# A change to a kernel

A Trainium2 kernel in Tile for eight cores. Each change is traced through the code before it is run; then its result is given, and at the end why.

## The inputs

From the reference program:

~~~python
kernel_name = 'mk_prb_d1_jaxref_r4_e89807'
_drawn_inputs = setup_float32
def setup_float32(seed: int=0):
    np.random.seed(seed)
    _w = jnp.asarray
    def _L0_attn_setup():
        import jax, jax.numpy as jnp
        import numpy as np
        B, T, D, H, R = (1, 1024, 256, 16, 64)
        HD = D // H
        STD = 0.02
        def _low_rank_proj(x, a, b):
            mid = jnp.einsum('btd,hdr->bhtr', x, a)
            return jnp.einsum('bhtr,hrd->bhtd', mid, b)
        key = jax.random.key(0)
        ks = jax.random.split(key, 8)
        return {'hidden_states': jax.random.normal(ks[0], (B, T, D), jnp.float32), 'q_a': STD * jax.random.normal(ks[1], (H, D, R), jnp.float32), 'q_b': STD * jax.random.normal(ks[2], (H, R, HD), jnp.float32), 'k_a': STD * jax.random.normal(ks[3], (H, D, R), jnp.float32), 'k_b': STD * jax.random.normal(ks[4], (H, R, HD), jnp.float32), 'v_w': STD * jax.random.normal(ks[5], (D, D), jnp.float32), 'v_b': jnp.zeros((D,), jnp.float32), 'o_w': STD * jax.random.normal(ks[6], (D, D), jnp.float32), 'o_b': jnp.zeros((D,), jnp.float32)}
    _L0_attn_in = _L0_attn_setup()
    def _L0_ffn_setup():
        import jax, jax.numpy as jnp
        import numpy as np
        N_EXPERT_CAPACITY = 2
        key = jax.random.key(0)
        k1, k2, k3, k4 = jax.random.split(key, 4)
        B, S, D, E, F = (8, 256, 256, 8, 512)
        x = jax.random.normal(k1, (B, S, D), dtype=jnp.float32)
        choice_w = jax.random.uniform(k2, (E, D), dtype=jnp.float32, minval=-1.0, maxval=1.0) * (1.0 / np.sqrt(D))
        w1 = jax.random.uniform(k3, (E, D, F), dtype=jnp.float32, minval=-1.0, maxval=1.0) * (1.0 / np.sqrt(D))
        w2 = jax.random.uniform(k4, (E, F, D), dtype=jnp.float32, minval=-1.0, maxval=1.0) * (1.0 / np.sqrt(F))
        return {'x': x, 'choice_w': choice_w, 'w1': w1, 'w2': w2}
    _L0_ffn_in = _L0_ffn_setup()
    _d = {'L0_attn_hidden_states': _L0_attn_in['hidden_states'], 'L0_attn_q_a': _L0_attn_in['q_a'], 'L0_attn_q_b': _L0_attn_in['q_b'], 'L0_attn_k_a': _L0_attn_in['k_a'], 'L0_attn_k_b': _L0_attn_in['k_b'], 'L0_attn_v_w': _L0_attn_in['v_w'], 'L0_attn_v_b': _L0_attn_in['v_b'], 'L0_attn_o_w': _L0_attn_in['o_w'], 'L0_attn_o_b': _L0_attn_in['o_b'], 'L0_ffn_choice_w': _L0_ffn_in['choice_w'], 'L0_ffn_w1': _L0_ffn_in['w1'], 'L0_ffn_w2': _L0_ffn_in['w2']}
    _x0 = _d['L0_attn_hidden_states']
    _d['L0_attn_hidden_states'] = jax.random.normal(jax.random.fold_in(jax.random.key(0), 1), (16, 512, 256), dtype=_x0.dtype)
    del _x0
    return _d
def setup_float32(seed=0):
    import zlib
    import numpy as np
    out = dict(_drawn_inputs(seed))
    spreads = {'L0_attn_v_b': (0.0, 0.292), 'L0_attn_o_b': (0.0, 0.1)}
    factors = {'L0_attn_q_a': 8.0,
     'L0_attn_q_b': 8.0,
     'L0_attn_k_a': 8.0,
     'L0_attn_k_b': 8.0,
     'L0_attn_v_w': 4.8}
    for name, (base, spread) in spreads.items():
        noise = np.random.default_rng([zlib.crc32(name.encode()), seed]).standard_normal(out[name].shape)
        drawn = base * np.exp(spread * noise) if base else spread * noise
        out[name] = jnp.asarray(drawn.astype(out[name].dtype))
    for name, factor in factors.items():
        out[name] = (out[name] * factor).astype(out[name].dtype)
    return out
def setup_inputs():
    return {k: jnp.asarray(v).astype(jnp.bfloat16) for k, v in setup_float32(0).items()}
~~~

## The kernel

This version passes the check below.

~~~python
from concourse.libnrt import PhysicalAddress
from concourse.replica_groups import get_dma_mask_from_physical, logical_to_physical_core_id
from contextlib import ExitStack
from itertools import chain
import concourse.bass as bass
import concourse.tile as tile
from concourse import mybir
from concourse.masks import make_identity
F32 = mybir.dt.float32
BF = mybir.dt.bfloat16
I32 = mybir.dt.int32
U16 = mybir.dt.uint16
ACT = mybir.ActivationFunctionType
ALU = mybir.AluOpType
AX = mybir.AxisListType
CORES = ("core_a", "core_b", "hbm")
SHIFT = 26.0
def input_shard_spec():
    return {"L0_attn_hidden_states": (CORES, None, None)}
def kernel(tc, ins, outs):
    nc = tc.nc
    V, A, G, PE, SY = nc.vector, nc.scalar, nc.gpsimd, nc.tensor, nc.sync
    x = ins["L0_attn_hidden_states"]
    out = outs[0]
    NB = 2
    with (
        tc.sbuf_pool(name="cst", bufs=1) as cst,
        tc.sbuf_pool(name="wrk", bufs=2) as wrk,
        tc.sbuf_pool(name="ptp", bufs=12) as ptp,
        tc.psum_pool(name="psc", bufs=2) as psc,
        tc.psum_pool(name="psm", bufs=2) as psm,
        tc.psum_pool(name="psy", bufs=1) as psy,
        tc.tile_pool(name="drm", bufs=1, space=bass.MemoryType.DRAM) as drm,
    ):
        def sb(shape, dt, name):
            return cst.tile(shape, dt, name=name)
        early_cm = tc.sbuf_pool(name="early", bufs=1)
        early = early_cm.__enter__()
        def eb(shape, dt, name):
            return early.tile(shape, dt, name=name)
        def mps(shape, dt, name="mps"):
            return psm.tile(shape, dt, name=name, tag="mps")
        epst = sb([128, 1], F32, "epst")
        V.memset(epst[:], 1e-5)
        warm = sb([128, 1], F32, "warm")
        A.activation(warm[:], epst[:], ACT.Sqrt)
        x_sb = sb([128, 8, 256], BF, "x_sb")
        aT = {(nm, g): eb([128, 1, 1024], BF, f"aT{nm}{g}") for nm in "kq" for g in range(2)}
        def load_aT(q, nm, g):
            src = ins[f"L0_attn_{nm}_a"][:, :, :].flatten().rearrange("(m c) -> m c", c=128)
            q.dma_start_transpose(out=aT[nm, g][:], in_=src[1024 * g : 1024 * g + 1024, :])
        def load_b(q, nm, t_, g):
            src = ins[f"L0_attn_{nm}_b"][:, :, :].rearrange("h r e -> r h e")
            for hh in range(2):
                q.dma_start(out=t_[64 * hh : 64 * hh + 64, 8 * g : 8 * g + 8, hh], in_=src[:, 8 * g : 8 * g + 8])
        qb = eb([128, 16, 2, 16], BF, "qb")
        kb = eb([128, 16, 2, 16], BF, "kb")
        G.memset(kb[:], 0.0)
        G.memset(qb[:], 0.0)
        vw = eb([128, 2, 256], BF, "vw")
        owT = sb([128, 2, 256], BF, "owT")
        cw = eb([8, 256], BF, "cw")
        vb = sb([128, 2], BF, "vb")
        ob = sb([128, 256], BF, "ob")
        w1 = sb([128, 8, 2, 512], BF, "w1")
        w2 = sb([128, 8, 4, 256], BF, "w2")
        xv = x[:, :, :].rearrange("b (t p) d -> p (b t) d", p=128)
        SY.dma_start(out=x_sb[:, 0:2], in_=xv[:, 0:2])
        SY.dma_start(out=x_sb[:, 2:4], in_=xv[:, 2:4])
        load_aT(SY, "k", 0)
        load_aT(SY, "q", 0)
        load_b(A, "k", kb, 0)
        load_b(A, "q", qb, 0)
        SY.dma_start(out=x_sb[:, 4:8], in_=xv[:, 4:8])
        SY.dma_start(out=cw[:], in_=ins["L0_ffn_choice_w"][:, :])
        SY.dma_start(out=vw[:], in_=ins["L0_attn_v_w"][:, :].rearrange("(a p) i -> p a i", p=128))
        xT = eb([128, 2, 1024], BF, "xT")
        for b in range(NB):
            SY.dma_start_transpose(out=xT[:, :, 512 * b : 512 * b + 512], in_=x[b])
        load_b(SY, "k", kb, 1)
        load_aT(SY, "k", 1)
        load_b(SY, "q", qb, 1)
        load_aT(SY, "q", 1)
        SY.dma_start_transpose(out=owT[:], in_=ins["L0_attn_o_w"][:, :])
        with nc.allow_non_contiguous_dma(reason="512-byte bias vector"):
            SY.dma_start(out=vb[:], in_=ins["L0_attn_v_b"][:].rearrange("(a p) -> p a", p=128))
        SY.dma_start(out=ob[:], in_=ins["L0_attn_o_b"][:].partition_broadcast(128))
        for e in range(8):
            SY.dma_start(out=w1[:, e], in_=ins["L0_ffn_w1"][e].rearrange("(p h) f -> p h f", h=2))
        SY.dma_start(out=w2[:, 0:4], in_=ins["L0_ffn_w2"][0:4].rearrange("e (a p) d -> p e a d", p=128))
        SY.dma_start(out=w2[:, 4:8], in_=ins["L0_ffn_w2"][4:8].rearrange("e (a p) d -> p e a d", p=128))
        ip_i = sb([128, 1], I32, "ip_i")
        G.iota(ip_i[:], pattern=[[0, 1]], base=0, channel_multiplier=1)
        f_i = eb([128, 32], I32, "f_i")
        G.iota(f_i[:], pattern=[[1, 32]], base=0, channel_multiplier=0)
        wz = eb([128, 512], BF, "wz")
        V.memset(wz[:], 0.0)
        ident = sb([128, 128], BF, "ident")
        make_identity(nc, ident[:])
        tmp_i3 = sb([128, 1], I32, "tmp_i3")
        head4 = sb([128, 1], F32, "head4")
        mask4 = sb([128, 4], F32, "mask4")
        shb = sb([128, 1], F32, "shb")
        G.memset(shb[:], -SHIFT)
        mhalf = sb([128, 1], F32, "mhalf")
        G.memset(mhalf[:], -0.5)
        vpad = sb([128, NB * 4, 16, 32], BF, "vpad")
        identf = sb([128, 128], F32, "identf")
        make_identity(nc, identf[:])
        ones = sb([128, 128], BF, "ones")
        G.memset(ones[:], 1.0)
        oneh = sb([128, 2, 32], BF, "oneh")
        G.memset(oneh[:], 0.0)
        iota_p = sb([128, 1], F32, "iota_p")
        tmp_i2 = sb([128, 1], I32, "tmp_i2")
        c1 = sb([128, 1], F32, "c1")
        same8 = eb([128, 32], F32, "same8")
        NIT = 8
        cstep = sb([128, NIT], F32, "cstep")
        row_i = eb([128, 128, 8], I32, "row_i")
        iotaE = sb([128, 128, 8], BF, "iotaE")
        bd_i = eb([128, 128], I32, "bd_i")
        G.iota(bd_i[:], pattern=[[1, 128]], base=128, channel_multiplier=-1)
        rep16 = sb([128, 128], BF, "rep16")
        cc_i = eb([128, 8], I32, "cc_i")
        G.iota(cc_i[:], pattern=[[1, 8]], base=0, channel_multiplier=0)
        s4 = eb([128, 2], I32, "s4")
        s4f = eb([128, 2], F32, "s4f")
        maskc = sb([128, 8], F32, "maskc")
        gt = sb([128, 8, 16, 2], BF, "gt")
        G.memset(gt[:], 0.0)
        tk_i = eb([128, 4], I32, "tk_i")
        G.iota(tk_i[:], pattern=[[128, 4]], base=-256, channel_multiplier=1)
        q8 = eb([128, 1], I32, "q8")
        q8f = eb([128, 1], F32, "q8f")
        st = sb([128, 8, 6], F32, "st")
        mv = sb([128, 8, 2], F32, "mv")
        rstd = sb([128, 8], F32, "rstd")
        xn = sb([128, 8, 256], BF, "xn")
        va = sb([128, 8], F32, "va")
        sq = sb([128, 8], F32, "sq")
        def stats(t0, n):
            for i in range(t0, t0 + n):
                V.bn_stats(st[:, i], x_sb[:, i])
                if i > t0:
                    V.bn_aggr(mv[:, i - 1], st[:, i - 1])
            V.bn_aggr(mv[:, t0 + n - 1], st[:, t0 + n - 1])
        def norm(i):
            V.tensor_scalar(xn[:, i], x_sb[:, i], mv[:, i, 0:1], rstd[:, i : i + 1], ALU.subtract, ALU.mult)
        def dsl(ap2, H):
            return ap2.rearrange("p (m h) -> p h m", h=2)[:, H]
        xnT = sb([128, 2, 1024], BF, "xnT")
        WT = {}
        def w_fold(nm, g, tag, eng, wp=None):
            b_ = kb if nm == "k" else qb
            split = wp is not None
            if not split:
                wp = psy.tile([128, 8, 2, 16], F32, name="wp", tag=tag)
            for h in range(8):
                PE.matmul(
                    wp[:, h],
                    lhsT=aT[nm, g][:, 0, 128 * h : 128 * h + 128],
                    rhs=b_[:, 8 * g + h],
                    start=True, stop=True,
                )
            if not split:
                w_out(nm, g, eng, wp)
        def w_out(nm, g, eng, wp):
            w_ = sb([128, 2, 8, 16], BF, f"W{nm}{g}")
            src = wp[:].rearrange("p h a e -> p a h e")
            if eng is A:
                A.copy(w_[:], src)
            else:
                V.tensor_copy(w_[:], src)
            for H in range(2):
                WT[nm, g, H] = w_[:, H].rearrange("p h e -> p (h e)")
        qT = sb([128, 2, 1024], BF, "qT")
        kM = sb([128, 4, 2, 1024], BF, "kM")
        MORD = (0, 2, 1, 3)
        vT = sb([128, 2, 256], BF, "vT")
        def lps(shape, dt):
            return psy.tile(shape, dt, name="lps", tag="L")
        cwT = sb([128, 2, 8], BF, "cwT")
        sew = sb([128, 8], F32, "sew")
        lg = eb([128, 8, 8], F32, "lg")
        t1 = eb([128, 8, 8], F32, "t1")
        m8 = sb([128, 8], F32, "m8")
        s8 = sb([128, 8], F32, "s8")
        prob = eb([128, 8, 8], F32, "prob")
        prep = eb([128, 4, 16, 8], F32, "prep")
        VV = eb([128, 512], F32, "VV")
        lo = sb([128, 1], F32, "lo")
        thr = sb([128, 1], F32, "thr")
        cnt = sb([128, 1], F32, "cnt")
        cnt32 = eb([128, 32], F32, "cnt32")
        junk32 = eb([128, 32], F32, "junk32")
        npz = sb([128, 1], F32, "npz")
        junk = eb([128, 512], BF, "junk")
        msk = eb([128, 512], F32, "msk")
        cum = eb([128, 512], F32, "cum")
        zer = eb([128, 512], BF, "zer")
        pos = eb([128, 512], BF, "pos")
        posT = sb([128, 4, 16], BF, "posT")
        posd = drm.tile([128, 512], BF, name="posd")
        okt = sb([128, 4, 512], BF, "okt")
        yT = sb([128, 2, NB, 512], BF, "yT")
        pts = {}
        Ls = {}
        us = {}
        late_cm = tc.sbuf_pool(name="late", bufs=1, reuse_waits="tile")
        def lb(shape, dt, name):
            return late.tile(shape, dt, name=name)
        units = [(b, g, qd, kind) for g in range(2) for b in range(NB) for kind in range(5) for qd in range(2)]
        def score(i):
            b, g, qd, kind = units[i]
            u = psc.tile([128, 2, 512], F32, name="u", tag="sc")
            pt = ptp.tile([128, 2, 512], BF, name="pt")
            us[i] = u, pt
            if kind < 2:
                items = [(0, kind, 0)]
            elif kind < 4:
                items = [(0, kind - 2, 1), (384, kind - 2, 3)]
            else:
                items = [(0, 0, 2), (256, 1, 2)]
            for c0, par, j in items:
                n = 512 - 128 * j
                for bank in range(2):
                    r = qd + 2 * bank
                    rows = slice(64 * bank, 64 * bank + 64)
                    PE.matmul(
                        u[:, bank, c0 : c0 + n],
                        lhsT=kM[rows, 2 * qd + par, g, 512 * b + 128 * j : 512 * b + 128 * j + 128],
                        rhs=qT[rows, g, 512 * b + 128 * j : 512 * b + 512],
                        start=True, stop=True, skip_group_check=True,
                    )
                    pts[b, g, r, par, j] = (pt, bank, c0)
        def expo(i):
            u, pt = us.pop(i)
            kind = units[i][3]
            A.activation(pt[:], u[:], ACT.Exp, bias=shb[:], scale=0.25)
            if kind < 2:
                aps = [(pt[:, :, 0:128], [[0, 2], [1, 128]])]
            elif kind < 4:
                aps = [(pt[:, :, 0:128], [[0, 2], [1, 128]]), (pt[:, :, 384:512], [[0, 2], [1, 128]])]
            else:
                blk = pt[:].rearrange("p a (c t) -> p a c t", c=2)[:, :, :, 0:128]
                aps = [(blk, [[0, 2], [0, 2], [1, 128]])]
            for blk, pat in aps:
                G.affine_select(out=blk, in_=blk, pattern=pat, compare_op=ALU.is_ge, fill=0.0, base=0, channel_multiplier=-1)
        def av(b, g):
            Y = psy.tile([128, 512], F32, name="Y", tag="Y")
            L = psy.tile([128, 512], F32, name="L", tag="L")
            for jps in (((0, 0),), ((0, 1),), ((1, 0), (3, 0)), ((1, 1), (3, 1)), ((2, 0), (2, 1))):
                for j, par in jps:
                    n = 512 - 128 * j
                    for dst, lhs in ((Y, None), (L, oneh[:, par])):
                        for r in range(4):
                            pt, bank, c0 = pts[b, g, r, par, j]
                            PE.matmul(
                                dst[32 * r : 32 * r + 32, 128 * j : 512],
                                lhsT=vpad[:, b * 4 + j, g * 8 + 2 * r + par] if lhs is None else lhs,
                                rhs=pt[:, bank, c0 : c0 + n],
                                start=(j == 0 and par == 0), stop=(j == 2 and par == 1), skip_group_check=True,
                            )
                yield
            rl = wrk.tile([128, 512], BF, name="rl")
            with nc.allow_low_precision(reason="a factor of bf16 data"):
                V.reciprocal(rl[:], L[:])
            V.tensor_tensor(yT[:, g, b], Y[:], rl[:], ALU.mult)
            yield
            V.tensor_scalar(okt[:, 2 * b + g], rl[:], 1e-32, 1e30, ALU.max, ALU.min)
            V.tensor_tensor(okt[:, 2 * b + g], okt[:, 2 * b + g], rl[:], ALU.is_equal)
            yield
        def g_w(nm):
            wp = mps([128, 8, 2, 16], F32)
            w_fold(nm, 1, None, V, wp)
            yield
            w_out(nm, 1, V, wp)
            yield
        def g_proj_v(b):
            for s2 in range(2):
                pp = mps([128, 2, 256], F32)
                for s in range(2):
                    t = b * 4 + s2 * 2 + s
                    for H in range(2):
                        PE.matmul(pp[:, s], lhsT=xnT[:, H, 128 * t : 128 * t + 128], rhs=vT[:, H], start=(H == 0), stop=(H == 1))
                t0 = b * 4 + s2 * 2
                src = pp[:].rearrange("p s (hp par e) -> p (s hp) par e", par=2, e=16)
                dst = vpad[:, t0 : t0 + 2].rearrange("p s (hp par) w -> p (s hp) (par w)", par=2)
                yield
                V.tensor_copy(dst.rearrange("p x (c e) -> p x c e", c=4)[:, :, 0::3], src)
                yield
        def g_proj_qk(b, g):
            sl = slice(512 * b, 512 * b + 512)
            pp = {}
            for nm in ("k", "q"):
                pp[nm] = mps([128, 512], F32)
                for H in range(2):
                    PE.matmul(pp[nm][:], lhsT=WT[nm, g, H], rhs=xnT[:, H, sl], start=(H == 0), stop=(H == 1))
                if nm == "k":
                    yield
            kt = wrk.tile([128, 512], BF, name="kt")
            A.copy(kt[:], pp["k"][:])
            for m in (1, 3):
                G.tensor_tensor(kM[:, m, g, sl], kt[:], mask4[:, m : m + 1].to_broadcast([128, 512]), ALU.mult)
            yield
            for m in (0, 2):
                V.tensor_scalar(kM[:, m, g, sl], kt[:], mask4[:, m : m + 1], None, ALU.mult)
            yield
            V.tensor_copy(qT[:, g, sl], pp["q"][:])
            yield
        def g_xnT1():
            tp = mps([128, 2, 512], BF)
            for i in range(4):
                for H in range(2):
                    PE.transpose(tp[:, H, 128 * i : 128 * i + 128], dsl(xn[:, 4 + i], H), ident[:])
            yield
            V.tensor_copy(xnT[:, :, 512:1024], tp[:])
        def g_search():
            vps = lps([128, 512], F32)
            for t in range(4):
                PE.transpose(vps[:, 128 * t : 128 * t + 128], prep[:, t].rearrange("p r k -> p (r k)"), identf[:])
            yield
            V.tensor_copy(VV[:], vps[:])
            yield
            for it in range(NIT):
                V.tensor_scalar(junk[:], VV[:], thr[:] if it else cstep[:, 0:1], None, ALU.is_ge, ALU.add, accum_out=cnt[:])
                yield
                V.transpose(cnt32[:], cnt[:].to_broadcast([128, 32]))
                yield
                V.scalar_tensor_tensor(junk32[:], cnt32[:], 127.5, same8[:], ALU.is_ge, ALU.mult, accum_out=npz[:])
                yield
                V.scalar_tensor_tensor(lo[:], npz[:], 9.0 ** -(it + 1), lo[:], ALU.mult, ALU.add)
                if it < NIT - 1:
                    V.tensor_tensor(thr[:], cstep[:, it + 1 : it + 2], lo[:], ALU.add)
                    yield
            V.tensor_scalar(msk[:], VV[:], lo[:], None, ALU.is_ge)
            yield
            V.tensor_tensor_scan(cum[:], msk[:], zer[:], 0.0, ALU.add, ALU.add)
            yield
            V.tensor_tensor(pos[:], cum[:], msk[:], ALU.mult)
            SY.dma_start(out=posd[:], in_=pos[:])
            yield
            ptps = mps([128, 4, 128], BF)
            for t in range(4):
                PE.transpose(ptps[:, t], pos[:, 128 * t : 128 * t + 128], ident[:])
            V.tensor_copy(posT[:], ptps[:].rearrange("p t (r k) -> p t r k", k=8)[:, :, :, 0])
            yield
        gsb = sb([128, 16], F32, "gsb")
        hTs = {}
        ohT = sb([128, 16, 512], BF, "ohT")
        def g_dispatch(b):
            oh = ohs[b]
            for t in range(4):
                V.tensor_tensor(oh[:, t], iotaE[:], posT[:, t, None, b * 8 : b * 8 + 8].to_broadcast([128, 128, 8]), ALU.is_equal)
                yield
            gp = mps([128, 2, 128], F32)
            for eh in range(2):
                for t in range(4):
                    for e4 in range(4):
                        PE.matmul(
                            gp[32 * e4 : 32 * e4 + 32, eh],
                            lhsT=gt[:, b * 4 + t].rearrange("p e k -> p (e k)"), rhs=oh[:, t, :, 4 * eh + e4],
                            start=(t == 0), stop=(t == 3), skip_group_check=True,
                        )
            gr = wrk.tile([128, 2, 128], BF, name="gr")
            V.tensor_copy(gr[:], gp[:])
            yield
            gq = mps([128, 2, 128], BF)
            for eh in range(2):
                PE.transpose(gq[:, eh], gr[:, eh], ident[:])
            flat = gq[:].rearrange("p h c -> p (h c)")
            pick = lambda k: bass.AP(tensor=flat.tensor, offset=flat.offset + k, ap=[flat.ap[0], [136, 2], [34, 4]])
            tc8 = wrk.tile([128, 8, 8], BF, name="tc8")
            V.tensor_tensor(
                tc8[:].rearrange("p (h e) c -> p h e c", h=2),
                pick(1)[:, :, :, None].to_broadcast([128, 2, 4, 8]),
                maskc[:, None, None, :].to_broadcast([128, 2, 4, 8]), ALU.mult,
            )
            V.tensor_copy(gsb[:, b * 8 : b * 8 + 8].rearrange("p (h e) -> p h e", h=2), pick(0))
            yield
            ip = mps([128, 64], F32)
            PE.matmul(ip[:], lhsT=rep16[:], rhs=tc8[:].rearrange("p e c -> p (e c)"), start=True, stop=True)
            idx = wrk.tile([128, 64], U16, name="idx")
            yield
            V.tensor_scalar(idx[:], ip[:], 256.0, 2.0, ALU.add, ALU.mult)
            for q in range(2):
                G.indirect_copy(
                    xin[:, b, 4 * q : 4 * q + 4].rearrange("p e s h -> p (e s) h"),
                    xnI[:, b],
                    idx[:, 32 * q : 32 * q + 32],
                    True,
                )
                yield
        def g_h(e):
            hT = late.tile([128, 4, 256], BF, name=f"hT{e}")
            hp = psc.tile([128, 4, 256], F32, name="hp", tag="sc")
            for f in range(4):
                for H in range(2):
                    PE.matmul(hp[:, f], lhsT=w1[:, e, H, 128 * f : 128 * f + 128], rhs=xin[:, :, e, :, H], start=(H == 0), stop=(H == 1))
            yield
            A.activation(hT[:], hp[:], ACT.Silu)
            hTs[e] = hT
        bias = sb([128, 256], F32, "bias")
        xb = sb([128, 8, 256], F32, "xb")
        def g_bias():
            vbb = wrk.tile([128, 2, 128], BF, name="vbb", bufs=1)
            V.tensor_copy(vbb[:], vb[:, :, None].to_broadcast([128, 2, 128]))
            yield
            bps = mps([128, 256], F32)
            for gi in range(2):
                PE.matmul(bps[:], lhsT=vbb[:, gi], rhs=owT[:, gi], start=(gi == 0), stop=(gi == 1))
            V.tensor_tensor(bias[:], bps[:], ob[:], ALU.add)
            yield
        def g_ohT():
            def bc(c):
                t_ = wrk.tile([128, 4, 512], BF, name="posbc")
                SY.dma_start(out=t_[:], in_=posd[:].rearrange("(r k) t -> r k t", k=8)[4 * c : 4 * c + 4, 0].partition_broadcast(128))
                return t_
            nxt = [bc(0), bc(1)]
            yield
            for c in range(4):
                cur = nxt.pop(0)
                for i in range(4):
                    V.tensor_scalar(ohT[:, 4 * c + i], cur[:, i], iota_p[:], None, ALU.is_equal)
                    if i == 1:
                        yield
                if c < 2:
                    nxt.append(bc(c + 2))
                yield
        flag = sb([1, 1], I32, "flag")
        okc = sb([1, 1], F32, "okc")
        cmask = sb([128, 896], BF, "cmask")
        def guard():
            fp = psy.tile([1, 512], F32, name="fp", tag="Y")
            for i in range(4):
                PE.matmul(fp[:], lhsT=ones[:, 0:1], rhs=okt[:, i], start=(i == 0), stop=(i == 3))
            okn = wrk.tile([1, 512], BF, name="okn", bufs=1)
            V.tensor_scalar(okn[:], fp[:], 512.0, None, ALU.is_equal, ALU.add, accum_out=okc[:])
            V.tensor_scalar(flag[:], okc[:], 512.0, None, ALU.not_equal)
            bad = nc.values_load(flag[:], min_val=0, max_val=1)
            with tc.If(bad != 0):
                vz = ohs[0].rearrange("p t s e -> p (t s e)").rearrange("p (t e s) -> p t e s", t=4, e=8)
                V.memset(vz, 0.0)
                hm = wrk.tile([128, 2], F32, name="hm", bufs=1)
                V.tensor_scalar(hm[:, 0:1], iota_p[:], 64.5, None, ALU.is_lt)
                V.tensor_scalar(hm[:, 1:2], iota_p[:], 64.5, None, ALU.is_gt)
                with tc.For_i(0, NB) as b, tc.For_i(0, 2) as g:
                    for c in range(8):
                        V.tensor_copy(
                            vz[:, :, c, 16 * c : 16 * c + 16],
                            vpad[:, bass.ds(4 * b, 4), bass.ds(8 * g + c, 1), 16 * (c % 2) : 16 * (c % 2) + 16].rearrange("p t o e -> p (t o) e"),
                        )
                    with tc.For_i(0, 4) as t:
                        exact(vz, hm, b, g, t)
        def exact(vz, hm, b, g, t):
            Yx = psy.tile([128, 128], F32, name="Yx", tag="Y")
            qh = wrk.tile([128, 2, 128], BF, name="qh", bufs=1)
            for u in range(2):
                V.tensor_scalar(
                    qh[:, u], qT[:, bass.ds(g, 1), bass.ds(512 * b + 128 * t, 128)].rearrange("p o t -> p (o t)"),
                    hm[:, u : u + 1], None, ALU.mult,
                )
            for c in range(8):
                S = psc.tile([128, 512], F32, name="S", tag="sc")
                PE.matmul(
                    S[:],
                    lhsT=qh[:, c // 4],
                    rhs=kM[:, c % 4, bass.ds(g, 1), bass.ds(512 * b, 512)].rearrange("p o t -> p (o t)"),
                    start=True, stop=True,
                )
                V.tensor_tensor(S[:], S[:], cmask[:, bass.ds(384 - 128 * t, 512)], ALU.add)
                mx = wrk.tile([128, 3], F32, name="mx")
                V.tensor_reduce(mx[:, 0:1], S[:], AX.X, ALU.max)
                V.tensor_scalar(mx[:, 0:1], mx[:, 0:1], -0.25, None, ALU.mult)
                P = ptp.tile([128, 512], F32, name="P", tag="pt")
                A.activation(P[:], S[:], ACT.Exp, bias=mx[:, 0:1], scale=0.25, accum_out=mx[:, 1:2])
                V.reciprocal(mx[:, 2:3], mx[:, 1:2])
                Pn = ptp.tile([128, 512], BF, name="Pn", tag="pt")
                V.tensor_scalar(Pn[:], P[:], mx[:, 2:3], None, ALU.mult)
                tp = mps([128, 512], BF)
                for j in range(4):
                    PE.transpose(tp[:, 128 * j : 128 * j + 128], Pn[:, 128 * j : 128 * j + 128], ident[:])
                PT = ptp.tile([128, 512], BF, name="PT", tag="pt")
                V.tensor_copy(PT[:], tp[:])
                for j in range(4):
                    PE.matmul(Yx[:], lhsT=vz[:, j, c], rhs=PT[:, 128 * j : 128 * j + 128], start=(c == 0 and j == 0), stop=(c == 7 and j == 3))
            V.tensor_copy(yT[:, bass.ds(g, 1), bass.ds(b, 1), bass.ds(128 * t, 128)].rearrange("p o u t -> p (o u t)"), Yx[:])
        xnI = sb([128, 2, 512, 2], BF, "xnI")
        order = tc.manual_schedule(
            engines={mybir.EngineType.PE, mybir.EngineType.Activation, mybir.EngineType.DVE, mybir.EngineType.Pool}
        )
        order.__enter__()
        G.iota(row_i[:], pattern=[[1, 128], [0, 8]], base=1, channel_multiplier=0)
        vp2 = vpad[:].rearrange("p t (h par) w -> p (t h) (par w)", par=2)
        G.memset(vp2[:, :, 16:48], 0.0)
        for par in range(2):
            G.memset(oneh[:, par, 16 * par : 16 * par + 16], 1.0)
        G.tensor_copy(iotaE[:], row_i[:])
        G.memset(cmask[:], 0.0)
        G.affine_select(out=cmask[:], in_=cmask[:], pattern=[[-1, 896]], compare_op=ALU.is_ge, fill=-3e38, base=384, channel_multiplier=1)
        G.memset(zer[:], 0.0)
        V.tensor_scalar(tmp_i3[:], ip_i[:], 4, 3, ALU.logical_shift_right, ALU.bitwise_and)
        V.tensor_scalar(tmp_i2[:], ip_i[:], 7, None, ALU.bitwise_and)
        V.tensor_scalar(q8[:], ip_i[:], 31, 3, ALU.bitwise_and, ALU.logical_shift_right)
        V.tensor_scalar(f_i[:], f_i[:], 3, None, ALU.logical_shift_right)
        V.tensor_copy(head4[:], tmp_i3[:])
        V.tensor_scalar(c1[:], tmp_i2[:], 1.0, None, ALU.add)
        V.tensor_copy(q8f[:], q8[:])
        for m in range(4):
            V.tensor_scalar(mask4[:, m : m + 1], head4[:], float(m), None, ALU.is_equal)
        V.tensor_scalar(same8[:], f_i[:], q8f[:], None, ALU.is_equal)
        for i in range(NIT):
            G.tensor_scalar(cstep[:, i : i + 1], c1[:], 9.0 ** -(i + 1), None, ALU.mult)
        dm = psc.tile([128, 2, 512], F32, name="dm", tag="sc")
        def warmup(n):
            for i in range(n):
                PE.matmul(dm[:, i % 2], lhsT=wz[:, 0:128], rhs=wz[:], start=True, stop=True, skip_group_check=True)
        warmup(10)
        stats(0, 4)
        A.activation(sq[:, 0:4], mv[:, 0:4, 1], ACT.Sqrt, bias=epst[:])
        A.activation(warm[:], shb[:], ACT.Exp)
        V.tensor_scalar(iota_p[:], ip_i[:], 1.0, None, ALU.add)
        V.tensor_scalar(s4[:, 0:1], ip_i[:], 4, None, ALU.logical_shift_right)
        V.reciprocal(rstd[:, 0:4], sq[:, 0:4])
        w_fold("k", 0, "Y", A)
        V.tensor_copy(s4f[:, 0:1], s4[:, 0:1])
        for i in range(4):
            norm(i)
        V.tensor_scalar(bd_i[:], bd_i[:], 15, None, ALU.bitwise_and)
        V.tensor_scalar(maskc[:], cc_i[:], s4f[:, 0:1], None, ALU.is_equal)
        V.tensor_scalar(rep16[:], bd_i[:], 0.0, None, ALU.is_equal)
        warmup(2)
        tp = mps([128, 2, 512], BF)
        for i in range(4):
            for H in range(2):
                PE.transpose(tp[:, H, 128 * i : 128 * i + 128], dsl(xn[:, i], H), ident[:])
        w_fold("q", 0, "L", A)
        for H in range(2):
            V.tensor_copy(xnT[:, H, 0:512], tp[:, H])
        stats(4, 2)
        pp = {nm: mps([128, 512], F32) for nm in "kq"}
        for nm in "kq":
            for H in range(2):
                PE.matmul(pp[nm][:], lhsT=WT[nm, 0, H], rhs=xnT[:, H, 0:512], start=(H == 0), stop=(H == 1))
        kt = wrk.tile([128, 512], BF, name="kt")
        A.copy(kt[:], pp["k"][:])
        A.copy(qT[:, 0, 0:512], pp["q"][:])
        for m in MORD:
            V.tensor_scalar(kM[:, m, 0, 0:512], kt[:], mask4[:, m : m + 1], None, ALU.mult)
        stats(6, 2)
        V.tensor_scalar(sq[:, 4:8], mv[:, 4:8, 1], 1e-5, None, ALU.add)
        G.tensor_tensor(rstd[:, 4:8], sq[:, 4:8], mhalf[:].to_broadcast([128, 4]), ALU.pow)
        score(0)
        expo(0)
        tpc = lps([128, 2, 8], BF)
        for c in range(2):
            PE.transpose(tpc[:, c], cw[:, 128 * c : 128 * c + 128], ident[0:8, 0:8])
        score(1)
        expo(1)
        V.tensor_copy(cwT[:], tpc[:])
        tpv = mps([128, 4, 128], BF)
        for H in range(2):
            for a in range(2):
                PE.transpose(tpv[:, H * 2 + a], dsl(vw[:, a], H), ident[:])
        score(2)
        rp = lps([128, 9, 8], F32)
        for c in range(2):
            PE.matmul(rp[:, 8], lhsT=ones[:], rhs=cwT[:, c], start=(c == 0), stop=(c == 1))
        for i in range(8):
            for c in range(2):
                PE.matmul(rp[:, i], lhsT=xT[:, c, 128 * i : 128 * i + 128], rhs=cwT[:, c], start=(c == 0), stop=(c == 1))
        V.tensor_copy(vT[:].rearrange("p h (a o) -> p (h a) o", a=2), tpv[:])
        V.tensor_copy(sew[:], rp[:, 8])
        norm(4)
        V.tensor_tensor(t1[:], mv[:, :, 0:1].to_broadcast([128, 8, 8]), sew[:, None, :].to_broadcast([128, 8, 8]), ALU.mult)
        norm(5)
        V.tensor_tensor(lg[:], rp[:, 0:8], t1[:], ALU.subtract)
        norm(6)
        V.tensor_tensor(lg[:], lg[:], rstd[:, :, None].to_broadcast([128, 8, 8]), ALU.mult)
        V.tensor_copy(gt[:, :, 0:8, 1].rearrange("p (b t) e -> p b t e", b=2), tk_i[:, None, :, None].to_broadcast([128, 2, 4, 8]))
        V.tensor_reduce(m8[:], lg[:], AX.X, ALU.max)
        norm(7)
        V.tensor_tensor(lg[:], lg[:], m8[:, :, None].to_broadcast([128, 8, 8]), ALU.subtract)
        expo(2)
        pv0, pv1, x1, routed, wk, wq = g_proj_v(0), g_proj_v(1), g_xnT1(), g_search(), g_w("k"), g_w("q")
        qk10, qk01, qk11 = g_proj_qk(1, 0), g_proj_qk(0, 1), g_proj_qk(1, 1)
        av00, av10, av01, av11 = av(0, 0), av(1, 0), av(0, 1), av(1, 1)
        d0, d1, bi = g_dispatch(0), g_dispatch(1), g_bias()
        def mass():
            V.memset(lo[:], 0.0)
            V.tensor_reduce(s8[:], lg[:], AX.X, ALU.add)
            V.reciprocal(s8[:], s8[:])
            V.tensor_tensor(prob[:], lg[:], s8[:, :, None].to_broadcast([128, 8, 8]), ALU.mult)
            pv = prob[:].rearrange("p (b t) e -> p t b e", b=2)
            for t in range(4):
                V.tensor_copy(prep[:, t].rearrange("p (b e) k -> p b e k", b=2), pv[:, t][:, :, :, None].to_broadcast([128, 2, 8, 8]))
            V.tensor_copy(gt[:, :, 0:8, 0], prob[:])
            yield
        ms = mass()
        plan = {
            2: [pv0],
            3: ["lg", x1, pv0, x1, ms],
            4: [pv0],
            5: [routed, pv0, routed, qk10],
            6: [qk10, routed],
            7: [routed, qk10, routed, routed, routed],
            8: [qk10, av00, routed, wk],
            9: [routed, wk, routed, routed, av00, "x0"],
            10: [wq, av00, routed, wq],
            11: [routed, pv1, routed, routed, "x1"],
            12: [av00, pv1, routed],
            13: [routed, pv1, routed, routed],
            14: [av00, pv1, routed],
            15: [av00, qk01, routed, routed, routed],
            16: [qk01, av10, av00, routed],
            17: [routed, qk01, av10, routed, routed],
            18: [qk01, av10, routed],
            19: [qk11, routed, routed, routed],
            20: [av10, qk11, routed],
            21: [routed, qk11, routed, routed, routed],
            22: [qk11, av10, routed],
            23: [av10, routed],
            24: [av01, routed],
            25: [routed, "late", d0, av01],
            26: [d0, d0, d0],
            27: [d1, d0],
            28: [d1, d0, av01],
            29: [d1, d0],
            30: [d0, d1, av01],
            31: [d0, d1],
            32: [av01, d1],
            33: [av01, d1],
            34: [av11, d1, av10],
            35: [d1, bi, bi],
            36: [av11],
            37: [av01],
            38: [av11],
            39: [av11],
        }
        score(3)
        for i in range(2, 40):
            if i > 2:
                score(i + 1) if i + 1 < 40 else None
                expo(i)
            for step in plan[i]:
                if step == "lg":
                    A.activation(lg[:], lg[:], ACT.Exp)
                elif step in ("x0", "x1"):
                    b = int(step[1])
                    G.tensor_copy(xnI[:, b], xnT[:, :, 512 * b : 512 * b + 512].rearrange("p h t -> p t h"))
                elif step == "late":
                    early_cm.__exit__(None, None, None)
                    late = late_cm.__enter__()
                    xin = lb([128, 2, 8, 128, 2], BF, "xin")
                    y = lb([128, 8, 2, 256], BF, "y")
                    ohs = [lb([128, 4, 128, 8], BF, "oh")[:], y[:].rearrange("p e b d -> p (e b d)").rearrange("p (t s e) -> p t s e", t=4, e=8)]
                else:
                    next(step, None)
        for i in range(8):
            G.tensor_tensor(xb[:, i], x_sb[:, i], bias[:], ALU.add)
        for gen in (routed, qk11, d0, d1, av00, av10, av01, bi):
            for _ in gen:
                pass
        order.__exit__(None, None, None)
        order = tc.manual_schedule(engines={mybir.EngineType.Activation, mybir.EngineType.Pool})
        order.__enter__()
        last = [av11]
        hs = chain(*[g_h(e) for e in range(8)])
        next(hs)
        for _ in last[0]:
            next(hs, None)
        for _ in hs:
            pass
        order.__exit__(None, None, None)
        for _ in g_ohT():
            pass
        guard()
        every = [w1[:, 2 * i : 2 * i + 2].rearrange("p e h f -> p (e h f)").rearrange("p (r d) -> p r d", r=8) for i in range(4)]
        every += [t_.rearrange("p g t -> p (g t)").rearrange("p (r d) -> p r d", r=8) for t_ in (qT[:], kM[:, 0], kM[:, 1], kM[:, 2])]
        mine = [lb([128, 256], BF, f"mine{i}") for i in range(8)]
        outv = out[:, :, :].rearrange("(r b) (t p) d -> b t p r d", b=2, p=128)
        with tc.collective(replica_groups=[list(range(8))], shared_outs=[w1[:], qT[:], kM[:]], sems=8) as cc:
            for b in range(NB):
                for eh in range(2):
                    yp = psc.tile([128, 4, 256], F32, name="yp", tag="sc")
                    for e4 in range(4):
                        e = eh * 4 + e4
                        for f in range(4):
                            PE.matmul(yp[:, e4], lhsT=hTs[e][:, f, 128 * b : 128 * b + 128], rhs=w2[:, e, f], start=(f == 0), stop=(f == 3))
                    for e4 in range(4):
                        e = eh * 4 + e4
                        g_ = gsb[:, b * 8 + e : b * 8 + e + 1]
                        A.activation(y[:, e, b], yp[:, e4], ACT.Copy, scale=g_)
                for t in range(4):
                    i = b * 4 + t
                    op = mps([128, 256], F32)
                    for g in range(2):
                        PE.matmul(op[:], lhsT=yT[:, g, b, 128 * t : 128 * t + 128], rhs=owT[:, g], start=(g == 0), stop=False)
                    for e in range(8):
                        PE.matmul(op[:], lhsT=ohT[:, b * 8 + e, 128 * t : 128 * t + 128], rhs=y[:, e, b], start=False, stop=(e == 7))
                    V.tensor_tensor(mine[i][:], op[:], xb[:, i], ALU.add)
            for arm in tc.SwitchCoreId([mybir.EngineType.Pool, mybir.EngineType.SP], n=128):
                rank = arm.logical % 8
                node = arm.pa.node_id
                root = PhysicalAddress.from_phys(logical_to_physical_core_id(arm.logical - rank, node), node_id=node)
                for i in range(8):
                    cc.remote_dma(
                        every[i][:, rank], mine[i][:], remote_sem=cc.sems[i], pid=root.pnc, routing_id=root.rid,
                        dma_engine_mask=get_dma_mask_from_physical(int(arm), root.phys),
                    )
                if rank == 0:
                    for i in range(8):
                        n = 0
                        for r in range(8):
                            src = logical_to_physical_core_id(arm.logical + r, node)
                            n += get_dma_mask_from_physical(src, root.phys).bit_count()
                        cc.wait_inc(cc.sems[i], n, acquire=[every[i]])
                        SY.dma_start(out=outv[i // 4, i % 4], in_=every[i])
        late_cm.__exit__(None, None, None)
~~~

## The check

Each version is built for the chip and then run in the instruction-level simulator with its race detector on. The run must end, and the outputs must be finite and agree with the reference within bounds. A version can fail by a data race, a semaphore race, a deadlock, NaN or inf, wrong values, a read of memory that it has not written, or a refusal by the build. The simulator fills memory that was never written with NaN and refuses most reads of bytes that still belong to an earlier tile. Tile gives a tile its slot at its first write; tiles of one tag take their slots in the order in which the code first writes them, while other ready work may be reordered; a deadlock over slots is found when the kernel is built.

## Change 1, to the kernel above

~~~diff
--- before.py
+++ after.py
@@ -111,6 +111,9 @@
         G.memset(ones[:], 1.0)
         oneh = sb([128, 2, 32], BF, "oneh")
         G.memset(oneh[:], 0.0)
+        se_i = eb([128, 8], I32, "se_i")
+        G.iota(se_i[:], pattern=[[-16, 8]], base=0, channel_multiplier=1)
+        sel = sb([128, 8], BF, "sel")
         iota_p = sb([128, 1], F32, "iota_p")
         tmp_i2 = sb([128, 1], I32, "tmp_i2")
         c1 = sb([128, 1], F32, "c1")
@@ -202,7 +205,7 @@
         pos = eb([128, 512], BF, "pos")
         posT = sb([128, 4, 16], BF, "posT")
         posd = drm.tile([128, 512], BF, name="posd")
-        okt = sb([128, 4, 512], BF, "okt")
+        rl = sb([128, 4, 32], BF, "rl")
         yT = sb([128, 2, NB, 512], BF, "yT")
         pts = {}
         Ls = {}
@@ -253,7 +256,7 @@
             for jps in (((0, 0),), ((0, 1),), ((1, 0), (3, 0)), ((1, 1), (3, 1)), ((2, 0), (2, 1))):
                 for j, par in jps:
                     n = 512 - 128 * j
-                    for dst, lhs in ((Y, None), (L, oneh[:, par])):
+                    for dst, lhs in ((L, oneh[:, par]), (Y, None)):
                         for r in range(4):
                             pt, bank, c0 = pts[b, g, r, par, j]
                             PE.matmul(
@@ -263,13 +266,23 @@
                                 start=(j == 0 and par == 0), stop=(j == 2 and par == 1), skip_group_check=True,
                             )
                 yield
-            rl = wrk.tile([128, 512], BF, name="rl")
+            Ls = wrk.tile([128, 512], BF, name="Ls")
+            A.copy(Ls[:], L[:])
+            yield
+            ltp = mps([128, 4, 8], F32)
+            for t in range(4):
+                PE.matmul(ltp[:, t], lhsT=Ls[:, 128 * t : 128 * t + 128], rhs=sel[:], start=True, stop=True)
+            rr = rl[:, 2 * b + g]
             with nc.allow_low_precision(reason="a factor of bf16 data"):
-                V.reciprocal(rl[:], L[:])
-            V.tensor_tensor(yT[:, g, b], Y[:], rl[:], ALU.mult)
-            yield
-            V.tensor_scalar(okt[:, 2 * b + g], rl[:], 1e-32, 1e30, ALU.max, ALU.min)
-            V.tensor_tensor(okt[:, 2 * b + g], okt[:, 2 * b + g], rl[:], ALU.is_equal)
+                V.reciprocal(rr, ltp[:].rearrange("p t c -> p (t c)"))
+            yield
+            R = mps([128, 512], F32)
+            for t in range(4):
+                PE.matmul(
+                    R[:, 128 * t : 128 * t + 128],
+                    lhsT=rr[:, 8 * t : 8 * t + 8, None].to_broadcast([128, 8, 16]), rhs=ident[:], start=True, stop=True,
+                )
+            V.tensor_tensor(yT[:, g, b], Y[:], R[:], ALU.mult)
             yield
         def g_w(nm):
             wp = mps([128, 8, 2, 16], F32)
@@ -429,15 +442,16 @@
                     nxt.append(bc(c + 2))
                 yield
         flag = sb([1, 1], I32, "flag")
-        okc = sb([1, 1], F32, "okc")
+        okc = sb([128, 1], BF, "okc")
         cmask = sb([128, 896], BF, "cmask")
         def guard():
-            fp = psy.tile([1, 512], F32, name="fp", tag="Y")
-            for i in range(4):
-                PE.matmul(fp[:], lhsT=ones[:, 0:1], rhs=okt[:, i], start=(i == 0), stop=(i == 3))
-            okn = wrk.tile([1, 512], BF, name="okn", bufs=1)
-            V.tensor_scalar(okn[:], fp[:], 512.0, None, ALU.is_equal, ALU.add, accum_out=okc[:])
-            V.tensor_scalar(flag[:], okc[:], 512.0, None, ALU.not_equal)
+            rlv = rl[:].rearrange("p a c -> p (a c)")
+            ok = wrk.tile([128, 128], BF, name="ok", bufs=1)
+            V.tensor_scalar(ok[:], rlv, 1e-32, None, ALU.is_ge)
+            V.scalar_tensor_tensor(ok[:], rlv, 1e30, ok[:], ALU.is_le, ALU.mult, accum_out=okc[:])
+            fp = psy.tile([1, 1], F32, name="fp", tag="Y")
+            PE.matmul(fp[:], lhsT=okc[:], rhs=ones[:, 0:1], start=True, stop=True)
+            V.tensor_scalar(flag[:], fp[:], 16384.0, None, ALU.not_equal)
             bad = nc.values_load(flag[:], min_val=0, max_val=1)
             with tc.If(bad != 0):
                 vz = ohs[0].rearrange("p t s e -> p (t s e)").rearrange("p (t e s) -> p t e s", t=4, e=8)
@@ -520,6 +534,7 @@
         stats(0, 4)
         A.activation(sq[:, 0:4], mv[:, 0:4, 1], ACT.Sqrt, bias=epst[:])
         A.activation(warm[:], shb[:], ACT.Exp)
+        V.tensor_scalar(sel[:], se_i[:], 0.0, None, ALU.is_equal)
         V.tensor_scalar(iota_p[:], ip_i[:], 1.0, None, ALU.add)
         V.tensor_scalar(s4[:, 0:1], ip_i[:], 4, None, ALU.logical_shift_right)
         V.reciprocal(rstd[:, 0:4], sq[:, 0:4])
@@ -610,32 +625,32 @@
             10: [wq, av00, routed, wq],
             11: [routed, pv1, routed, routed, "x1"],
             12: [av00, pv1, routed],
-            13: [routed, pv1, routed, routed],
+            13: [routed, pv1, av00, routed, routed],
             14: [av00, pv1, routed],
             15: [av00, qk01, routed, routed, routed],
-            16: [qk01, av10, av00, routed],
+            16: [av00, routed],
             17: [routed, qk01, av10, routed, routed],
-            18: [qk01, av10, routed],
-            19: [qk11, routed, routed, routed],
-            20: [av10, qk11, routed],
-            21: [routed, qk11, routed, routed, routed],
+            18: [qk01, qk01, av10, routed],
+            19: [qk11, av10, routed, routed, routed],
+            20: [av10, qk11, routed, bi],
+            21: [routed, qk11, av10, routed, routed, routed],
             22: [qk11, av10, routed],
             23: [av10, routed],
-            24: [av01, routed],
+            24: [av10, routed],
             25: [routed, "late", d0, av01],
-            26: [d0, d0, d0],
+            26: [d0, d0, d0, av01],
             27: [d1, d0],
             28: [d1, d0, av01],
-            29: [d1, d0],
-            30: [d0, d1, av01],
-            31: [d0, d1],
+            29: [d1, d0, av01],
+            30: [d0, d1],
+            31: [d0, d1, av01],
             32: [av01, d1],
             33: [av01, d1],
-            34: [av11, d1, av10],
-            35: [d1, bi, bi],
+            34: [d1, av01],
+            35: [d1, bi, av11],
             36: [av11],
-            37: [av01],
-            38: [av11],
+            37: [av11],
+            38: [],
             39: [av11],
         }
         score(3)
~~~

### Trace

1. Hunks in order.
   - Constants: new `se_i` (I32, early pool) filled by a G iota, and `sel` [128, 8] BF.
   - `okt` [128, 4, 512] BF gives way to `rl` [128, 4, 32] BF.
   - `av`: L matmuls now come before Y. The tail becomes an A copy to `Ls`, four matmuls to `ltp` (tag mps), a reciprocal into `rl`, four matmuls to `R` (tag mps), and one V multiply into `yT`.
   - `guard`: `okc` becomes [128, 1] BF. Two V instructions test `rl`, and one matmul fills `fp` [1, 1] on tag Y.
   - One V line fills `sel`. The plan is rearranged.

2. `sel`. The iota value is p - 16c, from `pattern=[[-16, 8]]` and `channel_multiplier=1`. `is_equal` 0 then puts a single 1 at p = 16c in column c. `oneh[:, par]` is 1 in columns 16·par to 16·par + 15, so L row 32r + 16par + k holds the sum of head 2r + par for every k. Row 16c is therefore head c. `se_i` is written by G before V reads it, and Tile tracks that dependency. `sel` is written right after `stats(0, 4)`, long before step 15. Correct.

3. `ltp` shape. `Ls[:, 128t : 128t+128]` is [128 rows, 128 tokens] and `sel` is [128, 8], so the output is [128 tokens, 8]. For t = 0, 1, 3 the columns are 0–7, 8–15, 24–31 of one bank. Each matmul has `start=True` over the same bank. This clears the bits but not the data, and nothing accumulates later, so the four pieces survive.

4. `R` values. `lhsT` is `rr[:, 8t:8t+8]` broadcast to [128, 8, 16], giving output row 16c + e. Multiplied by `ident` it becomes rr of head c at each token. Y row 32r + 16par + e is the same head, so the arithmetic layout agrees. The lhsT has step 0 in its last dim; the Trainium skill gives no ban on that for a stationary operand within its partition. Each `R` piece is 128 fp32 of one 2 KiB bank.

5. Operands of the closing line: `V.tensor_tensor(yT[:, g, b], Y[:], R[:], ALU.mult)`. `Y` comes from `psy.tile`, a PSUM pool. `R` is `mps([128, 512], F32)`, which is `psm.tile`, also PSUM. Does anything copy one of them to SBUF first? No line does; the old code multiplied Y by `rl` from `wrk`, which is SBUF. The Trainium skill's PSUM page states that a VectorE instruction may take at most one tensor input from PSUM, and that with two the second reads as zeros with no error on the chip. Neither input is a [P, 1] pointer scalar, so that exception does not cover it. The operand pair is illegal, and it occurs in all four `av` calls.

6. Consequence of step 5 if the build let it through: R would read as zeros, yT would be 0, and the attention term would vanish from `mine`. The guard examines `rl`, not yT, so `flag` would stay 0 and no exact path would repair it. That route ends in finite wrong values. A build that applies the operand rule stops first.

7. `okc`. It is now BF and takes `accum_out=okc[:]` from `scalar_tensor_tensor`. Is it inside an `allow_low_precision` block? The only such block in `av` wraps the reciprocal, and `guard` has none. The other `accum_out` targets, `cnt`, `npz` and `mx`, are F32. The sum is at most 128, exact in bf16, so the value is harmless, but a low-precision accumulation check would have something to object to. The printed lines do not show that check, so this is a second, weaker ground for refusal.

8. Guard value: each partition counts 128 entries, and the matmul sums 128 partitions to 16384, matching `16384.0`. `fp` on tag Y comes after the last Y. `rl` is fully written by four `av` calls (indices 2b+g = 0, 2, 1, 3). Closed.

9. Plan counts. `av` now yields five times for groups, then after the copy, after the reciprocal and after the multiply: 8 steps. av00 runs at 8, 9, 10, 12, 13, 14, 15, 16. av10 runs at 17–24. av01 runs at 25, 26, 28, 29, 31, 32, 33, 34. av11 gets 35, 36, 37, 39 and finishes in the `last` loop. qk01 still has four: 15, 17, 18, 18.

10. Are pt tiles exponentiated before use? av01 covers units 20–29. At 25 it reads units 20 and 21; at 26 it reads 22 and 23; at 31 it reads 28 and 29. av10 covers 10–19 and reads 18 and 19 at 21. With 12 pt slots, unit 16 needs unit 4's slot, read at step 10. No cycle.

11. mps slots (2). At 15, `ltp` is filled and consumed by the reciprocal in the same step, and qk01's `pp["k"]` takes the other slot. At 16, R takes the freed one and is consumed. At 17, `pp["q"]` takes it, then A copies pp["k"]. `bi` at 20 only builds `vbb`, and its bps at 35 is consumed in that step. Closed.

12. Tags Y and L: L is released by the A copy, Y by the multiply at step 16, and av10 allocates at 17. In the second manual block A alternates Silu and the `Ls` copy, while PE is free to reorder. No circular wait shows. The local `Ls` in `av` only hides the unused dict.

13. Weighing. Layout, counts and slots hold. The certain fault is the two-PSUM-input multiply, present on every schedule, with the bf16 `accum_out` outside a low-precision block beside it. Both are matters a build check meets before any run. The forecast is a refusal by the build, with wrong values the fallback if the operand rule is not checked there.

Verdict before the run: the build refuses it (chance of passing: 12 in 100).

### Result

The version was refused by the build.

~~~text
AssertionError: matmul: the stationary operand (lhsT) lowers to [[128, 128], [1, 8], [0, 16]], which must be a [K, M] pattern with exactly one free dimension (got 3 dims including the partition dim); slice or rearrange lhsT so its free dims merge (the compiler back end: "RHS AP can only have one free dimension")
~~~

## Trying a fix

The build refuses the stationary operand of the `R` matmuls. `rr[:, 8 * t : 8 * t + 8, None].to_broadcast([128, 8, 16])` lowers to 8 columns of step 1, each repeated 16 times with step 0. Those two free dims cannot merge into one M of 128. Step 4 of the trace let this operand through. This repair stores the 16 copies, so that 128 elements lie side by side; repeating at the reciprocal's output keeps the rest of the new path. No other printed matmul has a broadcast as `lhsT`. The refusal comes before the closing multiply, where step 5's fault still stands: `Y` and `R` are both in PSUM. `R` first goes to `yT` in SBUF, exactly, since each element is one bf16 value times 1.

~~~diff
--- before.py
+++ after.py
@@ -276,4 +276,6 @@
             with nc.allow_low_precision(reason="a factor of bf16 data"):
                 V.reciprocal(rr, ltp[:].rearrange("p t c -> p (t c)"))
+            rx = wrk.tile([128, 32, 16], BF, name="rx")
+            V.tensor_copy(rx[:], rr[:, :, None].to_broadcast([128, 32, 16]))
             yield
             R = mps([128, 512], F32)
@@ -281,7 +283,8 @@
                 PE.matmul(
                     R[:, 128 * t : 128 * t + 128],
-                    lhsT=rr[:, 8 * t : 8 * t + 8, None].to_broadcast([128, 8, 16]), rhs=ident[:], start=True, stop=True,
+                    lhsT=rx[:, 8 * t : 8 * t + 8].rearrange("p c e -> p (c e)"), rhs=ident[:], start=True, stop=True,
                 )
-            V.tensor_tensor(yT[:, g, b], Y[:], R[:], ALU.mult)
+            V.tensor_copy(yT[:, g, b], R[:])
+            V.tensor_tensor(yT[:, g, b], Y[:], yT[:, g, b], ALU.mult)
             yield
         def g_w(nm):
~~~

Each slice of `rx` is 8 by 16 contiguous elements and merges to 128 columns, and the multiply now has one PSUM input. `rx` adds 2 KiB per partition over two buffers, less than the 4 KiB that `okt` gave up. `R` is still consumed in its own step, so the two mps slots hold. The main risk is a fault that the refusal hid, above all the bf16 `accum_out` in `guard`; passing is more likely than not. Chance of passing: 70 in 100.

The patched version passed the check.

The run confirms that a stored `rx` as `lhsT` is accepted and that the outputs agree with `R` passing through `yT`; it was not run on a chip. The patch cures the fault and keeps the change's path. It gives up a direct multiply for two more `tensor_copy` calls. The closing hunk was not tested alone, so its need in the check is not proven. Copying `Y` to SBUF instead would mend the same operand pair.

## Why change 1 failed

The rule comes from the build's message: a matmul's stationary operand needs one free dimension beside its partitions. Before the change no `lhsT` was a broadcast: `L` went through the reciprocal straight to a VectorE multiply, and `g_bias` stored its repeats in `vbb` before its matmul. The operand pair of the closing multiply is a separate matter, which the message does not report.

On a chip. The build refuses this version, so no program exists and nothing reaches a chip.

The trace in hindsight. The forecast of a refusal was right, but by a wrong cause: step 13 rested on "the two-PSUM-input multiply", while the message reports the stationary operand.

Step 4 had the broadcast in hand and closed it with "gives no ban on that for a stationary operand".

Step 13 also counts the "bf16 `accum_out`" among matters for the build. That is false: the patched version keeps `okc` BF as the `accum_out` target in `guard`, and it builds. This settles the doubt of step 7.

Step 5's operand pair is real by the PSUM page, and the patched version lacks it. No run shown tells whether the build refuses that pair, and the outcome in step 6 was not run either. The counts in steps 8 to 11 hold on recounting.

To carry over. When a change feeds a matmul a broadcast or sliced `lhsT`, write out its lowered steps and counts and check that the free dims merge into one. When it moves a factor into PSUM, recount the PSUM inputs of each VectorE instruction that uses it.
